# A change to a kernel

A Trainium2 kernel in raw Bass. Each change is traced through the code before it is run; then its result is given, and at the end why.

## The inputs

The reference program's inputs, by name, type and shape:

~~~text
x: float32 [32, 64, 128]
ctx_1024: float32 [32, 1601, 128]
mask_BxS2_bk0: bool [32, 1601]
L0_xattn_ln_x_g: float32 [128]
L0_xattn_ln_x_b: float32 [128]
L0_xattn_ln_l_g: float32 [128]
L0_xattn_ln_l_b: float32 [128]
L0_xattn_Wq: float32 [128, 1024]
L0_xattn_Wkv: float32 [128, 2048]
L0_xattn_Wout: float32 [1024, 128]
L0_xattn_ln_o_g: float32 [128]
L0_xattn_ln_o_b: float32 [128]
L0_attn_Wq: float32 [128, 128]
L0_attn_bq: float32 [128]
L0_attn_Wk: float32 [128, 128]
L0_attn_bk: float32 [128]
L0_attn_Wv: float32 [128, 128]
L0_attn_bv: float32 [128]
L0_attn_Wo: float32 [128, 128]
L0_attn_bo: float32 [128]
L0_attn_slopes: float32 [16]
L0_ffn_clip_x: float32 [1]
L0_ffn_clip_down: float32 [1]
L0_ffn_w_gate: float32 [352, 128]
L0_ffn_w_up: float32 [352, 128]
L0_ffn_w_down: float32 [128, 352]
~~~

## The kernel

This version passes the check below. Parts that the changes do not touch are left out, as marked.

~~~python
import collections
from contextlib import ExitStack
import numpy as np
import concourse.bass as bass
from concourse import mybir
F32 = mybir.dt.float32
F16 = mybir.dt.float16
BF16 = mybir.dt.bfloat16
U8 = mybir.dt.uint8
I32 = mybir.dt.int32
I8 = mybir.dt.int8
ALU = mybir.AluOpType
ACT = mybir.ActivationFunctionType
AX = mybir.AxisListType
B, M, N, D, H, E = 32, 64, 1601, 128, 16, 64
HQ = H * M
PAIRS = B // 2
P = 128
HALF = HQ // 2
LAG = 2
# ... lines 21 to 26 left out
FPAD = 384
# ... lines 28 to 41 left out
class Plan:
    def __init__(self, first, split, at):
        self.own = False
# ... lines 45 to 55 left out
        self.STEPS = len(self.steps)
# ... lines 57 to 62 left out
        odd, inner = self.of_batch(1, at["ODD"]), self.of_queries(at["NEXT"]) + self.of_batch(0, at["EVEN"])
# ... lines 64 to 96 left out
    def rows(self, t):
        tile, half = self.steps[t]
        return P if half is None or tile > 1 else (M, self.TAIL)[tile]
# ... lines 100 to 105 left out
WHOLE = Plan(0, ({0}, {0}), dict(
    STATS={14: (0, 5), 15: (5, 9), 16: (9, 13)}, AGGR=17, RSTD=18, XHAT=20, MASK=21,
    START=dict(QP=[-3, -3], QC=[-2, -2], QL=[-1, -1], T=[0.5, 1.5, 2.5, 3.5], MAX=[11 + m // 3 + 0.5 * (m % 3 > 0) for m in range(32)], MT=23),
    ODD=dict(T=[0.5, 1.5, 2.5, 3.5], MAX=[11 + m // 3 + 0.5 * (m % 3 > 0) for m in range(32)], MT=23),
    NEXT=dict(QP=[5.5, 6.5], QC=[24.5, 26.5], QL=[33.5, 35.5]),
    EVEN=dict(T=[28.5, 29.5, 30.5, 31.5], MAX=[39 + m // 3 + 0.5 * (m % 3 > 0) for m in range(32)], MT=51), XV={8: (0, 3), 9: (3, 6), 10: (6, 9), 11: (9, 11), 12: (11, 13)},
    RDEN=(8, 8),
    MOVE=28, ST1=[10, 11, 14, 15], YN=[13, 17], XB=18, ST2=19, M0=21, P0=21, X1=22, X1B=23, M1=22, P1=23, XH=24, XHT=25, XHT_OUT=26, QKV=27, QKV_OUT=28,
    VBLK=29, KEXP=30, SC=34, ALIBI=[35, 37], SMAX=37, SHIFT=38, EXP=40, PT=[41, 43], PT_OUT=[42, 44],
    PV=45, CX=47, CXT=48, CXT_OUT=49, WO=50, X2=51, P2=51, XF=53))
WINDOW = Plan(N - 400, ({0, 1, 2, 3, 4}, {0, 1, 2, 3, 4}), dict(
    STATS={4: (0, 4)}, AGGR=4, RSTD=5, XHAT=6, MASK=7,
    START=dict(QP=[-3, -3], QC=[-2, -2], QL=[-1, -1], T=[-2.5], MAX=[1, 1, 2, 2, 3, 3, 4, 4], MT=5),
    ODD=dict(T=[0], MAX=[2.5, 3, 3, 3.5, 4, 4, 4.5, 5], MT=6), AHEAD=[15.5],
    NEXT=dict(QP=[0, 0.5], QC=[1.5, 6.5], QL=[8.5, 9.5]),
    EVEN=dict(T=[7.5], MAX=[10.5, 11, 11, 11.5, 12, 12, 12.5, 13], MT=14), XV={2: (0, 4)},
    RDEN=(3, 7), MOVE=11, ST1=[3, 4, 5, 6], YN=[6, 7], XB=8, ST2=8, M0=9, P0=9, X1=10, X1B=17, M1=10, P1=11,
    XH=12, XHT=13, XHT_OUT=13, QKV=14, QKV_OUT=14, VBLK=15, KEXP=16, SC=17, ALIBI=[18, 20], SMAX=22, SHIFT=23, EXP=24,
    PT=[24, 25], PT_OUT=[24, 25], PV=26, CX=27, CXT=28, CXT_OUT=28, WO=29, X2=30, P2=31, XF=31))
class Drain:
    def __init__(self, own, at):
# ... lines 127 to 138 stand in the diff
    es = ExitStack()
    with es:
        sb = lambda name, shape, dt: es.enter_context(nc.sbuf_tensor(name, shape, dt))
        def happened(value):
# ... lines 143 to 158 left out
        s_last_den = es.enter_context(nc.semaphore("last_den"))
        s_last_rden = es.enter_context(nc.semaphore("last_rden"))
# ... lines 161 to 189 left out
        s_ffn_done = es.enter_context(nc.semaphore("ffn_done"))
# ... lines 191 to 206 left out
        s_latents_moved = es.enter_context(nc.semaphore("latents_moved"))
# ... lines 208 to 246 left out
        s_uc_copied = es.enter_context(nc.semaphore("uc_copied"))
        s_ul_copied = es.enter_context(nc.semaphore("ul_copied"))
        s_st1_done = es.enter_context(nc.semaphore("st1_done"))
# ... lines 250 to 309 left out
        wvF = sb("wvF", [P, 2, HQ], F32)
        wout_sb = sb("wout_sb", [P, 8, D], F32)
# ... lines 312 to 335 left out
        z_c = words(0, 2, HQ)
        z_l = words(2048, 2, HQ)
        u_first = words(4096, HQ)
        rdenb = words(5120, 8, 2 * M)
        y_n = words(6144, 8, 2 * M)
# ... lines 341 to 393 left out
        fwT = sb("fwT", [P, 2, FPAD], BF16)
# ... lines 395 to 415 left out
        sel = sb("sel", [P, E], F32)
# ... lines 417 to 419 left out
        bank = [es.enter_context(nc.psum_tensor(f"bank{k}", [P, 512], F32)) for k in range(8)]
        ubank, sbank, jbank, abank = bank[0:2], bank[2:4], bank[4:6], bank[6:8]
# ... lines 422 to 429 left out
        def setup_bank(kind, k):
            return bank[SETUP_BANK[kind, k]]
        LATE_JOBS = sorted(((kind, k) for kind in ("wv", "lt", "aw") for k, at in enumerate(LATE[kind]) if at is not None),
                           key=lambda j: LATE[j[0]][j[1]])
        LATE_BY_ACT = ("wv", "aw")
        def late_made(kind, k):
            return LATE_JOBS.index((kind, k)) + 1
        def late_bank(kind, k):
            return abank[LATE_JOBS.index((kind, k)) % 2]
        def late_done(kind, k):
            by_act = kind in LATE_BY_ACT
            count = sum((j in LATE_BY_ACT) == by_act for j, _ in LATE_JOBS[:late_made(kind, k)])
            return (s_late_act if by_act else s_late_dve), count
# ... lines 443 to 445 left out
        def ffn_at(t):
            return [(n, kind, k) for n, (kind, k) in enumerate(FFN_JOBS) if FFN[kind][k] == t]
        block_of = lambda j: slice(4 * j, 4 * j + 4)
        def heads_of(t, half, odd):
            at = HALF * odd + 256 * half
            return t[:, :, at:at + 256]
        by_batch = lambda bk: bk[:, :].rearrange("p (k c) -> p k c", k=2)
        def banks_of(plan, i, job):
            return [bank[(job.first + c) % 8] if i is None else jbank[(plan.IN_START + (0 if isinstance(i, int) and i == 0 else plan.IN_FIRST) + job.first + c) % 2] for c in range(job.banks)]
        def slot_of(plan, k, t):
            return (k * plan.STEPS + t) % RING
        def background(plan, i, since, s, tail):
            for back in range(2):
                if since > back:
                    tail(plan, i - 1 - back, s + back * 2 * plan.STEPS)
        def drain_pairs(plan, tail, first, end):
            for s in range(first, end):
                if plan is WINDOW:
                    tail(BEFORE_LAST, PAIRS - 2, s)
                tail(LAST_PAIR, PAIRS - 1, s)
        def tail_banks(plan):
            return jbank if plan.own else abank
# ... lines 468 to 474 stand in the diff
        def on_dve(m):
            return m + 1 - on_pool(m)
        block = es.enter_context(nc.Block())
        @block.sync
        def _(sp):
# ... lines 480 to 503 left out
            def den_rows(b, par, pair):
                sp.wait_ge(s_ul_copied, 2 * b + 2)
                sp.wait_ge(s_uc_copied, 2 * b + 2)
                if happened(b):
                    sp.wait_ge(s_rden_ready, b)
                sp.dma_start(dcol[:, 0, :], z_c[127:128, par, :]).then_inc(s_den_col, 16)
                if par == 0:
                    sp.wait_ge(s_latents_moved, pair + 1)
                sp.dma_start(dcol[:, 1, :], z_l[127:128, par, :]).then_inc(s_den_col, 16)
# ... lines 513 to 517 left out
            def rden_spread(b, par):
                sp.wait_ge(s_den_stored, 16 * b + 16)
                row = den_dram[par, :].rearrange("(h c q) -> h c q", h=2, q=M)
                for odd in range(2):
                    sp.dma_start(rdenb[E * odd:E * odd + E, :, M * par:M * par + M], row[odd].partition_broadcast(E)).then_inc(s_den_loaded, 16)
# ... lines 523 to 541 left out
            def load_ffn():
                sp.wait_ge(s_qk_moved[1], 32 * PAIRS - 32)
# ... lines 544 to 547 left out
            def attention(plan):
# ... lines 549 to 551 left out
                sp.dma_start(lat[:, 4:PAIRS, :], x_pairs[:, 4:PAIRS, :]).then_inc(s_in_lat_rest, 16)
# ... lines 553 to 557 left out
                sp.dma_start(wout_sb[:, :, :], wout.rearrange("(c p) n -> p c n", p=P)).then_inc(s_in_wout, 16)
# ... lines 559 to 633 left out
        def _(pool):
# ... lines 635 to 719 left out
            def tail(plan, p, s):
# ... lines 721 to 747 left out
            def attention(plan):
# ... lines 749 to 763 left out
                def body(i, since, last):
                    for s in range(2 * plan.STEPS):
# ... lines 766 to 774 left out
                        background(plan, i, since, s, tail)
                        if since < 2:
                            late_weights(s + 2 * plan.STEPS * since)
                body(0, 0, False)
                body(1, 1, False)
                with pool.Fori(2, PAIRS - 1) as i:
                    body(i, 2, False)
                body(PAIRS - 1, 2, True)
# ... lines 783 to 789 stand in the diff
            with pool.If(pool.value_load(early_flag[0:1, 0:1], min_val=0, max_val=1) == 0):
# ... lines 791 to 797 stand in the diff
            for j in range(4):
                pool.wait_ge(s_h8_ready, j + 1)
                part = slice(512 * j, 512 * j + 512)
                g.tensor_copy(hq[:, 2, part], h8[:, 2, part]).then_inc(s_hq_ready, 1)
            for j in range(2):
# ... lines 803 to 805 left out
        def _(act):
            a = nc.scalar
            act.dma_start(mask8[:, :], mask).then_inc(s_in_mask, 16)
            for n, w in enumerate((lnl_g, lnl_b, lnx_g, lnx_b)):
# ... lines 810 to 820 left out
            for m, gain, k, shift in ((3, "gl", 1, cols["bl"]), (0, "gx", 0, None), (1, "gl", 1, fold_col[:, 2:3]), (2, "gx", 0, cols["bx"])):
                width = P if shift is None else P - 1
                op = a.activation(fold_map[:, m, 0:width], ident[:, 0:width], ACT.Identity, scale=cols[gain], bias=fold_col[:, k:k + 1])
                if shift is not None:
# ... lines 825 to 831 left out
            def setup(plan):
                for kind, k in SETUP:
# ... lines 834 to 836 left out
                    if kind == "mask":
                        view = lambda r, c0, c1: bk[0:r, c0 * B:c1 * B].rearrange("p (c b) -> p b c", b=B)
                        tail = P if plan.PAIRED else plan.TAIL
# ... lines 840 to 844 left out
                    if kind == "wq":
                        a.activation(wq_h[:, HALF * k:HALF * k + HALF], bk[:, :], ACT.Copy, scale=Q_IN).then_inc(s_wq_hi, 1)
# ... lines 847 to 850 left out
            def late_weights(s):
# ... lines 852 to 857 left out
                for kind, k in late_at(s):
# ... lines 859 to 861 left out
                    if kind == "wv":
                        a.activation(wvF[:, k // 2, HALF * (k % 2):HALF * (k % 2) + HALF], bk[:, :], ACT.Copy).then_inc(s_late_act, 1)
# ... lines 864 to 867 left out
            def prep(plan, i, last, t):
                n = 0 if i is None else i + 1
                for job in plan.jobs(i, last):
# ... lines 871 to 880 left out
                    if job.kind == "QC":
# ... lines 882 to 884 left out
                        for odd in range(2):
                            dst = heads_of(qkc_h if i is None else qkn_h, job.index, odd)
                            a.activation(dst, by_batch(both[odd]), ACT.Identity, bias=ident[:, 127:128]).then_inc(s_qk_hi, 1)
                    if job.kind == "QL":
                        for odd in range(2):
                            a.activation(heads_of(qkl_h, job.index, odd), by_batch(both[odd]), ACT.Copy).then_inc(s_qk_hi, 1)
            def probs(plan, i, k, t, part):
# ... lines 892 to 894 left out
                if part == 1:
                    if (k, t) in plan.SPLIT:
# ... lines 897 to 899 left out
                        a.activation(p_all[0:r, (plan.halves_made(0, k, t) - 1) % 2, :], sbank[t % SRING][0:r, :], ACT.Exp, bias=bias).then_inc(s_probs_ready, 1)
# ... lines 901 to 908 left out
                else:
                    a.activation(p32[0:r, slot, :], sbank[t % SRING][0:r, :], ACT.Exp, bias=bias).then_inc(s_probs_ready, 1)
            def copy_context_part(plan, b, pair, k, h):
# ... lines 912 to 914 left out
                a.activation(z_c[:, k, HALF * h:HALF * h + HALF], ubank[h][:, :], ACT.Copy).then_inc(s_uc_copied, 1)
            def copy_latents_part(plan, b, pair, k, h):
                act.wait_ge(s_values_done, b * plan.STEPS + min(h + 1, plan.LAT))
                if k == 0 and happened(pair):
                    act.wait_ge(s_latents_moved, pair)
                dst = u_first if k == 0 else z_l[:, 1, :]
                a.activation(dst[:, HALF * h:HALF * h + HALF], ubank[h][:, :], ACT.Copy).then_inc(s_ul_copied, 1)
            def move_latents(p):
                act.wait_ge(s_ul_copied, 4 * p + 2)
                if happened(2 * p):
                    act.wait_ge(s_yn_done, 2 * p)
                a.activation(z_l[:, 0, :], u_first, ACT.Copy).then_inc(s_latents_moved, 1)
# ... lines 927 to 931 left out
            def drained(plan, p, s):
                self_exp(plan, p, s)
                tail(plan, p, s)
            def tail(plan, p, s):
# ... lines 936 to 966 left out
            def attention(plan):
# ... lines 968 to 1000 left out
                drain_pairs(plan, drained, 0, 12)
# ... lines 1002 to 1006 left out
            drain_pairs(None, drained, 12, DRAIN_STEPS)
# ... lines 1008 to 1015 left out
            for m in range(12):
                c = m % 3
                act.wait_ge(s_gate_made, m + 1)
                if m in POOL_TILES:
                    if on_pool(m) > 1:
                        act.wait_ge(s_h_pool, on_pool(m) - 1)
                    a.activation(pool_sil, bank[2 + m % 3][:, :], ACT.Silu, scale=sgu[:, 0, c:c + 1]).then_inc(s_silu_ready, 1)
                    act.wait_ge(s_up_made, m + 1)
                    a.activation(pool_up, up_bank[m % 3][:, :], ACT.Identity, scale=sgu[:, 1, c:c + 1]).then_inc(s_up_copied, 1)
                else:
                    if on_dve(m) > 2:
                        act.wait_ge(s_h_ready, on_dve(m) - 2)
                    a.activation(sil[:, on_dve(m) % 2, :], bank[2 + m % 3][:, :], ACT.Silu, scale=sgu[:, 0, c:c + 1]).then_inc(s_silu_ready, 1)
            for j in range(4):
                act.wait_ge(s_h8_ready, j + 1)
                part = slice(512 * j, 512 * j + 512)
                a.activation(hq[:, 0:2, part], h8[:, 0:2, part], ACT.Copy).then_inc(s_hq_act, 1)
        @block.tensor
        def _(pe):
            mm = nc.tensor.matmul
# ... lines 1036 to 1042 left out
            for k in range(2):
                mm(setup_bank("wq", k)[:, :], fold_map[:, 3, :], wq_sb[:, HALF * k:HALF * k + HALF], start=True, stop=True).then_inc(s_setup_made, 1)
# ... lines 1045 to 1085 left out
            def ffn_weights(plan, t):
                for n, kind, k in ffn_at(t):
                    bk = jbank[n % 2]
                    if n < 2:
                        pe.wait_ge(s_jobs_taken, plan.base(PAIRS - 1) + sum(j.banks for j in plan.LAST))
                    else:
                        pe.wait_ge(s_ffn_done, n - 1)
# ... lines 1093 to 1108 left out
            def make(plan, i, last, job):
# ... lines 1110 to 1123 left out
                if job.kind == "QP":
# ... lines 1125 to 1130 left out
                    for c in range(4 * job.index, 4 * job.index + 4):
                        to, heads = bk[:, (c % 4) * P:(c % 4) * P + P], slice(c * P, c * P + P)
# ... lines 1133 to 1135 left out
                if job.kind in ("QC", "QL"):
                    cl = ("QC", "QL").index(job.kind)
                    if i is None:
                        pe.wait_ge(s_setup_dve, setup_done("wk", 2 * cl + 1))
                        pe.wait_ge(s_mask_made, 1)
                    pe.wait_ge(s_jobs_taken, plan.through(i, last, "QP", None, job.index))
                    for c in range(4 * job.index, 4 * job.index + 4):
                        to = slice((c % 4) * M, (c % 4) * M + M)
# ... lines 1144 to 1147 left out
                if job.kind == "MAX":
                    hq_tile, part = divmod(job.index, plan.PARTS)
# ... lines 1150 to 1156 left out
                    col = slice(hq_tile * P, hq_tile * P + P)
# ... lines 1158 to 1198 left out
            def values(plan, i, k, t):
# ... lines 1200 to 1210 left out
                if tile == 0 and happened(2 * b - 1 + max(halves)):
                    pe.wait_ge(s_uc_copied, 2 * b - 1 + max(halves))
                if tile == 1:
                    pe.wait_ge(s_ul_copied, 2 * b + max(halves) + 1)
                    pe.wait_ge(s_xv_ready, b + 1)
                r = M if half is None else plan.rows(t)
                parts = [(ubank[hf], slice(r * hf, r * hf + r) if half is None else slice(0, r)) for hf in halves]
                c = plan.chunk(tile)
                last = tile in (0, plan.TILES - 1)
                if split:
                    halves_of = lt[:, k, :, :] if tile == 0 else xv_halves[:, k, c, :, :]
                    for n, (row, prob) in enumerate(((1, 0), (0, 0), (0, 1))):
                        for bk, at in parts:
                            op = mm(bk[:, :], halves_of[at, row, :], p_halves[at, slot, prob, :], start=tile < 2 and n == 0, stop=last and n == 2)
                else:
                    for bk, at in parts:
                        op = mm(bk[:, :], xv[at, k, c, :], p32[at, slot, :], start=tile < 2, stop=last)
                op.then_inc(s_values_done, 1)
            def before_self_scores(plan, p, s):
                if s == plan.at["SC"]:
                    pe.wait_ge(s_kexp_ready, p + 1)
                    if plan.own:
                        pe.wait_ge(s_qk_ready, p + 1)
                    if not plan.own:
# ... lines 1235 to 1237 left out
            def transposed_group(m):
                to = (*ubank, *abank)[m]
                if m < 2:
                    pe.wait_ge(s_uc_copied, 2 * B)
                    pe.wait_ge(s_ul_copied, 2 * B)
                if m >= 2:
                    pe.wait_ge(s_x2_ready, PAIRS - 1)
                for c in range(4):
                    pair = 4 * m + c
# ... lines 1247 to 1263 stand in the diff
                        pe.wait_ge(s_latents_moved, p + 1)
                        if not happened(p):
                            pe.wait_ge(*late_done("lt", 2))
                        if happened(p) and not plan.own:
                            pe.wait_ge(s_self_scores, 2 * p - 1)
                    if q == 2 and happened(p) and not plan.own:
                        pe.wait_ge(s_self_scores, 2 * p)
                        if at["X2"] < 2 * plan.STEPS:
                            pe.wait_ge(s_x2_ready, p)
                    for c in (2 * q, 2 * q + 1):
                        for cl, z in enumerate((z_c, z_l)):
                            for odd in range(2):
                                head, col = (2 * c + odd) * E, HALF * odd + c * M
                                op = mm((one, two)[q // 2][E * odd:E * odd + E, (c % 4) * P:(c % 4) * P + P], wvF[:, cl, head:head + E],
                                        z[:, :, col:col + M], start=cl == 0, stop=cl == 1)
                    if q in (1, 3):
                        op.then_inc(s_st1_done, 1)
                if plan.own:
                    for m in (m for m in range(3) if XFT_AT[m] == s):
                        transposed_group(m)
                for g in (g for g in range(2) if plan.own and at["ST2"][g] == s):
                    pe.wait_ge(s_yn_done, 2 * p + g + 1)
                    for c in range(4 * g, 4 * g + 4):
                        op = mm(sbank[1][:, 0:D], y_n[:, c, :], wout_sb[:, c, :], start=c == 0, stop=c == 7)
                    if g == 1:
                        op.then_inc(s_attn_a, 1)
                if s == at["ST2"]:
                    pe.wait_ge(s_yn_done, 2 * p + 2)
                    pe.wait_ge(s_in_wout, 16)
                    for c in range(8):
                        op = mm(one[:, 0:D], y_n[:, c, :], wout_sb[:, c, :], start=c == 0, stop=c == 7)
                    op.then_inc(s_attn_a, 1)
                if s == at["XHT"]:
                    pe.wait_ge(s_xh_ready, p + 1)
                    nc.tensor.transpose(one[:, 0:P], xh[:, :], ident[:, :]).then_inc(s_attn_a, 1)
                if s == at["QKV"]:
                    pe.wait_ge(s_xhT_ready, p + 1)
                    mm(one[:, 0:P], awT[:, 0, :], xhT[:, :], start=True, stop=True)
                    op = mm(two[:, 0:P] if plan.own else one[:, P:2 * P], awT[:, 1, :], xhT[:, :], start=True, stop=True)
                    if plan.own:
                        op.then_inc(s_last_key, 1)
                    for k in range(2):
                        for half in range(2):
                            op = mm((sbank[0] if plan.own else one)[64 * half:64 * half + 64, (2 + k) * P:(3 + k) * P], xhT[:, k * M:k * M + M], awT[:, 2, :], start=True, stop=True)
                    op.then_inc(s_attn_a, 1)
                if s == at["SC"]:
                    for hf in range(2):
                        rws = slice(64 * hf, 64 * hf + 64)
                        for k in range(2):
                            op = mm(scores_banks(plan)[hf][64 * k:64 * k + 64, :], qT[rws, k * M:k * M + M], kexp[rws, k, :, :], start=True, stop=True)
                        op.then_inc(s_attn_b, 1)
                for m in (m for m in range(2) if s in at["PT"] and at["PT"][m] == s):
# ... lines 1316 to 1322 stand in the diff
                        op = nc.tensor.transpose(probs_bank(plan, m)[:, c * P:c * P + P], tsc[:, 2 * hp:2 * hp + 2, :].rearrange("p h k -> p (h k)"), ident[:, :])
                    op.then_inc(s_attn_b, 1)
                for g in (g for g in range(2) if plan.own and at["PV"][g] == s):
                    pe.wait_ge(s_pT_ready, 2 * p + g + 1)
                    pe.wait_ge(s_vblk_ready, p + 1)
                    for hp in range(4 * g, 4 * g + 4):
                        for k in range(2):
                            op = mm(two[64 * k:64 * k + 64, 18 * hp:18 * hp + 18], pT[:, hp, k * M:k * M + M], vblk[:, k, hp, :], start=True, stop=True)
                    if g == 1:
                        op.then_inc(s_attn_b, 1)
                if s == at["PV"]:
                    pe.wait_ge(s_pT_ready, 2 * p + 2)
                    pe.wait_ge(s_vblk_ready, p + 1)
                    for k in range(2):
                        for hp in range(8):
                            op = mm(two[64 * k:64 * k + 64, 18 * hp:18 * hp + 18], pT[:, hp, k * M:k * M + M], vblk[:, k, hp, :], start=True, stop=True)
                    op.then_inc(s_attn_b, 1)
                if s == at["CXT"]:
                    pe.wait_ge(s_cx_ready, p + 1)
                    nc.tensor.transpose(two[:, 0:P], cx[:, :], ident[:, :]).then_inc(s_attn_b, 1)
# ... lines 1343 to 1351 stand in the diff
                    prep(plan, None, False, t)
                    prep(plan, None, False, t + 0.5)
                def body(i, since, last):
                    for s in range(2 * plan.STEPS):
                        k, t = divmod(s, plan.STEPS)
# ... lines 1357 to 1360 left out
                        if t >= LAG:
                            values(plan, i, k, t - LAG)
                        elif since or k == 1:
                            values(plan, i - 1 + k, 1 - k, t - LAG + plan.STEPS)
                        prep(plan, i, last, s + 0.5)
                        background(plan, i, since, s, tail)
# ... lines 1367 to 1370 left out
                body(0, 0, False)
                body(1, 1, False)
                pe.wait_ge(*late_done("lt", 3))
                with pe.Fori(2, PAIRS - 1) as i:
                    body(i, 2, False)
# ... lines 1376 to 1383 stand in the diff
            with pe.If(pe.value_load(early_flag[0:1, 0:1], min_val=0, max_val=1) == 0):
                attention(WINDOW)
            with pe.Else():
                attention(WHOLE)
            drain_pairs(None, drained, 12, DRAIN_STEPS)
            pe.wait_ge(s_uc_copied, 2 * B)
            transposed_group(3)
            pe.wait_ge(s_amax_ready, 1)
# ... lines 1392 to 1397 stand in the diff
                rows = slice(P * c, P * c + P)
                if c == 0:
                    pe.wait_ge(s_xqT_ready, tg + 1)
                if happened(m - 2):
                    pe.wait_ge(s_silu_ready, m - 2)
                if m - 3 in POOL_TILES:
                    pe.wait_ge(s_up_copied, on_pool(m - 3))
                elif m >= 3:
# ... lines 1406 to 1415 stand in the diff
                for c4 in range(4):
                    for c, (f0, n) in enumerate(FC):
                        at = (4 * j + c4) * P
                        op = mm(bank[(0, 1, 2, 3)[j]][:, c4 * D:c4 * D + D], hq[0:n, c, at:at + P], fwdT[0:n, c, :], start=c == 0, stop=c == 2)
                op.then_inc(s_down_made, 1)
        @block.vector
        def _(dve):
            v = nc.vector
            def link(op):
                link.count += 1
                op.then_inc(s_dve_link, 1)
                dve.wait_ge(s_dve_link, link.count)
            link.count = 0
# ... lines 1429 to 1461 left out
            def setup(plan):
                latents_centred(0)
                for kind, k in SETUP_LO:
# ... lines 1465 to 1472 left out
                    if kind == "wk":
                        dve.wait_ge(s_wk_hi, k + 1)
                        part = slice(4 * (k % 2), 4 * (k % 2) + 4)
# ... lines 1476 to 1509 left out
            def ffn_weights(t):
# ... lines 1511 to 1528 left out
                for n, kind, k in ffn_at(t):
                    bk = jbank[n % 2]
                    dve.wait_ge(s_ffn_made, n + 1)
                    if kind == "fw":
                        v.tensor_copy(fwT[:, k, 0:FF], bk[:, :].bitcast(BF16)[:, 0:FF]).then_inc(s_ffn_done, 1)
                    if kind == "fwd":
                        v.tensor_copy(fwdT[:, 0:2, :].rearrange("p c d -> p (c d)"), bk[:, :].bitcast(BF16)[:, 0:2 * P])
                        v.tensor_copy(fwdT[0:96, 2, :], bk[0:96, :].bitcast(BF16)[:, 2 * P:3 * P]).then_inc(s_ffn_done, 1)
                    if kind == "wd":
                        v.tensor_copy(wdrow[:, :], bk[:, 0:D]).then_inc(s_ffn_done, 1)
# ... lines 1539 to 1557 left out
            def prep(plan, i, last, t):
                n = 0 if i is None else i + 1
                for job in plan.jobs(i, last):
# ... lines 1561 to 1571 left out
                    if job.kind == "QP":
                        dve.wait_ge(s_qk_hi, n * QJOBS + QP_HI[job.index])
                        part = lambda q: q[:, 4 * job.index:4 * job.index + 4, :].rearrange("p c t -> p (c t)")
                        v.scalar_tensor_tensor(part(q_l), bk[:, :], Q_OUT, part(q_h), ALU.mult, ALU.subtract).then_inc(s_jobs_taken, 1)
                    if job.kind == "QC":
                        for odd in range(2):
                            dve.wait_ge(s_qk_hi, n * QJOBS + QC_HI[job.index] + odd)
                            hi, lo = (qkc_h, qkc_l) if i is None else (qkn_h, qkn_l)
                            v.scalar_tensor_tensor(heads_of(lo, job.index, odd), by_batch(both[odd]), ident[:, 127:128], heads_of(hi, job.index, odd), ALU.add, ALU.subtract).then_inc(s_jobs_taken, 1)
                    if job.kind == "QL":
                        for odd in range(2):
                            dve.wait_ge(s_qk_hi, n * QJOBS + QL_HI[job.index] + odd)
                            v.tensor_tensor(heads_of(qkl_l, job.index, odd), by_batch(both[odd]), heads_of(qkl_h, job.index, odd), ALU.subtract).then_inc(s_jobs_taken, 1)
                    if job.kind == "MAX":
                        hq_tile, part = divmod(job.index, plan.PARTS)
                        width = 512 if part < plan.PARTS - 1 else plan.KEYS - 512 * part + M
                        v.tensor_reduce(mx[:, hq_tile, part:part + 1], bk[:, 0:width], AX.X, ALU.max).then_inc(s_jobs_taken, 1)
# ... lines 1589 to 1597 left out
            def normalise(plan, b, k, t):
                if t == plan.at["RDEN"][k]:
# ... lines 1600 to 1604 left out
                    v.reciprocal(rcol[:, :], rcol[:, :]).then_inc(s_rden_ready, 1)
# ... lines 1606 to 1611 left out
            def self_context(plan, p, s):
                at, two = plan.at, tail_banks(plan)[1]
                if s == at["CX"]:
                    dve.wait_ge(s_attn_b, p * 7 + 5)
                    src = two[:, 0:8 * 18].rearrange("p (a b e) -> p a b e", b=2, e=AE + 1)
                    v.reciprocal(sden[:, :, :].unsqueeze(3), src[:, :, :, AE:AE + 1]).then_inc(s_sden_ready, 1)
# ... lines 1618 to 1620 left out
            def drained(plan, p, s):
                self_context(plan, p, s)
                tail(plan, p, s)
                final(plan, p, s)
            def tail(plan, p, s):
# ... lines 1626 to 1632 stand in the diff
                    if plan.own:
                        dve.wait_ge(s_den_loaded, 64 * p + 32)
                    else:
                        dve.wait_ge(s_den_loaded, 64 * p + 64)
                    if plan.own:
                        dve.wait_ge(s_last_rden, g + 1)
                    v.tensor_tensor(y_n[:, 4 * g:4 * g + 4, :].rearrange("p c t -> p (c t)"), (one, two)[g][:, :],
                                    rdenb[:, 4 * g:4 * g + 4, :].rearrange("p c t -> p (c t)"), ALU.mult).then_inc(s_yn_done, 1)
                projected = sbank[1][:, 0:D] if plan.own else one[:, 0:D]
                if s == at["M0"]:
                    dve.wait_ge(s_attn_a, p * 3 + 1)
                    moments(projected, 0).then_inc(s_moments_a, 1)
                if s == at["X1"]:
                    dve.wait_ge(s_moments_a, p * 2 + 1)
                    v.scalar_tensor_tensor(t1[:, :], projected, smv[:, 0, 0:1], rows["go"][:, :], ALU.subtract, ALU.mult).then_inc(s_x1_link, 1)
                    dve.wait_ge(s_rstd_a, p * 2 + 1)
                    dve.wait_ge(s_xb_ready, p + 1)
                    dve.wait_ge(s_x1_link, p + 1)
                    v.scalar_tensor_tensor(x1[:, :], t1[:, :], srs[:, 0:1], xb[:, :], ALU.mult, ALU.add).then_inc(s_x1_ready, 1)
                if s == at["M1"]:
                    dve.wait_ge(s_x1_ready, p + 1)
                    moments(x1[:, :], 1).then_inc(s_moments_a, 1)
                if s == at["XH"]:
                    dve.wait_ge(s_rstd_a, p * 2 + 2)
                    centred(xh[:, :], x1[:, :], 1).then_inc(s_xh_ready, 1)
                if s == at["VBLK"]:
                    dve.wait_ge(s_qk_ready, p + 1)
                    if plan.own:
                        dve.wait_ge(s_attn_a, p * 3 + 3)
                    for half in range(2):
                        rws = slice(64 * half, 64 * half + 64)
                        for k in range(2):
                            src = (sbank[0] if plan.own else one)[rws, (2 + k) * P:(3 + k) * P].rearrange("p (a b e) -> p a b e", b=2, e=AE)[:, :, half, :]
# ... lines 1666 to 1668 left out
                if plan.own and s == at["KEXP"]:
# ... lines 1670 to 1675 left out
                for hf in (hf for hf in range(2) if s in at["ALIBI"] and at["ALIBI"][hf] == s):
# ... lines 1677 to 1679 left out
                    if plan.own:
                        part, top = tsc[:, 8 * hf:8 * hf + 8, :], smax[:, 8 * hf:8 * hf + 8]
                        dve.wait_ge(s_self_scores, 2 * p + 1 + hf)
                        v.tensor_reduce(top, part, AX.X, ALU.max).then_inc(s_smax_ready, 1)
                        dve.wait_ge(s_smax_ready, p + 1 + hf)
                        v.tensor_tensor(part, part, top.unsqueeze(2).to_broadcast([P, AH // 2, M]), ALU.subtract).then_inc(s_tsc_shifted, 1)
# ... lines 1686 to 1688 left out
                if s == at["X2"]:
                    dve.wait_ge(s_attn_b, p * 7 + 7)
                    dve.wait_ge(s_x1b_ready, p + 1)
                    v.tensor_tensor(x2[:, :], two[:, 0:D], x1b[:, :], ALU.add).then_inc(s_x2_ready, 1)
# ... lines 1693 to 1702 left out
            def attention(plan):
# ... lines 1704 to 1712 left out
                def body(i, since, last):
                    for s in range(2 * plan.STEPS):
# ... lines 1715 to 1726 left out
                        background(plan, i, since, s, tail)
# ... lines 1728 to 1732 left out
                        if last:
                            ffn_weights(s - plan.STEPS + WINDOW.STEPS)
                body(0, 0, False)
                body(1, 1, False)
# ... lines 1737 to 1743 stand in the diff
                attention(WINDOW)
# ... lines 1745 to 1751 stand in the diff
            v.tensor_reduce(fst[0:1, 1:2], bank[0][0:1, 0:P], AX.X, ALU.max).then_inc(s_xmax_one, 1)
            dve.wait_ge(s_xmax_ready, 1)
            link(v.tensor_scalar(fst[:, 2:3], bank[0][:, P:P + 1], sig[:, 0:1], 1.0 / QMAX, ALU.mult, ALU.mult))
            v.reciprocal(fst[:, 3:4], fst[:, 2:3]).then_inc(s_xscale_ready, 1)
            dve.wait_ge(s_xscale_ready, 1)
            dve.wait_ge(s_groups_out, 2)
            def quantised(m):
                part = slice(512 * m, 512 * m + 512)
                if m == 0:
                    link(v.tensor_scalar(xq32[:, part], xfT[:, part], fst[:, 3:4], MAGIC, ALU.mult, ALU.add))
                else:
                    dve.wait_ge(s_x_raised, m)
                link(v.tensor_scalar(xqT[:, part], xq32[:, part], MAGIC, QMAX, ALU.subtract, ALU.min))
                v.tensor_scalar(xqT[:, part], xqT[:, part], -QMAX - 1.0, None, ALU.max).then_inc(s_xqT_ready, 1)
# ... lines 1766 to 1789 left out
            v.tensor_reduce(fst[0:1, 5:6], bank[0][0:1, 0:P], AX.X, ALU.max).then_inc(s_hmax_one, 1)
            dve.wait_ge(s_hgmax_ready, 1)
            link(v.tensor_scalar(fst[:, 6:7], bank[0][:, P:P + 1], sig[:, 1:2], 1.0 / QMAX, ALU.mult, ALU.mult))
            v.reciprocal(fst[:, 7:8], fst[:, 6:7]).then_inc(s_hscale_ready, 1)
            dve.wait_ge(s_hscale_ready, 1)
            for j in range(4):
                part = slice(512 * j, 512 * j + 512)
                v.tensor_scalar(h8[:, :, part], hT[:, :, part], fst[:, 7:8], None, ALU.mult).then_inc(s_h8_ready, 1)
                if j == 0:
                    link(v.tensor_scalar(wdrow[:, :], wdrow[:, :], fst[:, 6:7], None, ALU.mult))
            for j in range(4):
                dve.wait_ge(s_down_made, j + 1)
                y = yout[:, j, :].rearrange("p (a d) -> p a d", a=4)
                v.tensor_tensor(y, bank[j][:, :].rearrange("p (a d) -> p a d", a=4), wdrow[:, :].unsqueeze(1).to_broadcast([P, 4, D]), ALU.mult).then_inc(s_y_scaled, 1)
# ... lines 1804 to 1822 left out
~~~

## The check

Each version is built for the chip and then run in the instruction-level simulator with its race detector on. The run must end, and the outputs must be finite and agree with the reference within bounds. A version can fail by a data race, a semaphore race, a deadlock, NaN or inf, wrong values, a read of memory that it has not written, or a refusal by the build. The simulator fills memory that was never written with NaN and refuses most reads of bytes that still belong to an earlier tile.

## Change 1, to the kernel above

~~~diff
--- before.py
+++ after.py
@@ -127,12 +127,12 @@
         self.own, self.at, self.STEPS = own, collections.defaultdict(lambda: -1, at), WINDOW.STEPS
 NEVER = dict(ST1=[], YN=[], ALIBI=[], PT=[], PT_OUT=[])
 BEFORE_LAST = Drain(False, dict(
-    NEVER, X1B=1, SC=-2, ALIBI=[1, 1], SMAX=1, SHIFT=2, EXP=2, PT=[5, 5], PT_OUT=[5, 5], PV=6, CX=8, CXT=9, CXT_OUT=9, WO=10, X2=11, P2=12, XF=14))
+    NEVER, X1B=1, SC=-2, ALIBI=[1, 1], SMAX=1, SHIFT=2, EXP=2, PT=[5, 5], PT_OUT=[5, 5], PV=6, CX=8, CXT=9, CXT_OUT=9, WO=10, X2=14, P2=15, XF=16))
 LAST_PAIR = Drain(True, dict(
-    XB=1, DEN=0, ST1=[1, 1, 1, 1], RDEN=[1, 2], YN=[1, 2], ST2=[3, 4], M0=5, P0=5, X1=6, M1=6, P1=6, XH=7, XHT=7, XHT_OUT=7, QKV=8, QKV_OUT=8,
-    KEXP=9, VBLK=10, SC=11, ALIBI=[12, 13], X1B=13, HALF_EXP=[12, 14], PT=[13, 14], PT_OUT=[13, 15],
+    XB=1, DEN=0, ST1=[], RDEN=[1, 2], YN=[1, 2], ST2=[3, 4], M0=5, P0=5, X1=6, M1=6, P1=6, XH=7, XHT=7, XHT_OUT=7, QKV=8, QKV_OUT=8,
+    KEXP=9, VBLK=10, SC=11, ALIBI=[12, 13], X1B=13, HALF_EXP=[12, 13], PT=[13, 14], PT_OUT=[14, 15],
     PV=[15, 16], CX=17, CXT=18, CXT_OUT=18, WO=19, X2=20, P2=20, XF=21))
-XFT_AT, XFT_OUT = [2, 2, 12], [2, 2]
+XFT_AT, XFT_OUT = [5, 5, 17], [5, 5]
 DRAIN_STEPS = 22
 def program(nc, x, ctx, mask, lnx_g, lnx_b, lnl_g, lnl_b, wq, wkv, wout, lno_g, lno_b,
             a_wq, a_bq, a_wk, a_bk, a_wv, a_bv, a_wo, a_bo, slopes, clip_x, clip_d, w_gate, w_up, w_down, out):
@@ -468,7 +468,7 @@
         def scores_banks(plan):
             return ubank if plan.own else abank
         def probs_bank(plan, m):
-            return sbank[m] if plan.own else abank[1]
+            return sbank[m] if plan.own else abank[m] if plan is BEFORE_LAST else abank[1]
         POOL_TILES = (1, 4, 7)
         def on_pool(m):
             return sum(n <= m for n in POOL_TILES)
@@ -783,7 +783,7 @@
                 if plan is WINDOW:
                     spread_keys(PAIRS - 2)
                 low_probs(plan, PAIRS - 1, 1, plan.STEPS - 1)
-                drain_pairs(plan, tail, 0, 14)
+                drain_pairs(plan, tail, 0, 16)
             pool.wait_ge(s_consts, 1)
             latents_rstd(0)
             pool.wait_ge(s_early_ready, 1)
@@ -791,7 +791,7 @@
                 attention(WINDOW)
             with pool.Else():
                 attention(WHOLE)
-            drain_pairs(None, tail, 14, DRAIN_STEPS)
+            drain_pairs(None, tail, 16, DRAIN_STEPS)
             for m in POOL_TILES:
                 pool.wait_ge(s_up_copied, on_pool(m))
                 g.tensor_tensor(hT[:, m % 3, 512 * (m // 3):512 * (m // 3) + 512], pool_up, pool_sil, ALU.mult).then_inc(s_h_pool, 1)
@@ -1247,17 +1247,34 @@
                     pe.wait_ge(s_pair_done, pair + 1)
                     op = nc.tensor.transpose(to[:, c * P:c * P + P], xf_all[:, pair, :], ident[:, :])
                 op.then_inc(s_groups_made, 1)
+            def heads_of(p, g, k):
+                for c in range(4 * g, 4 * g + 4):
+                    for cl, z in enumerate((z_c, z_l)):
+                        for odd in range(2):
+                            head, col = (2 * c + odd) * E, HALF * odd + c * M
+                            op = mm(jbank[g][E * odd:E * odd + E, (c % 4) * P + k * M:(c % 4) * P + k * M + M], wvF[:, cl, head:head + E],
+                                    z[:, k, col:col + M], start=cl == 0, stop=cl == 1)
+                return op
+            def even_heads(p, g):
+                pe.wait_ge(s_ffn_done, 4)
+                pe.wait_ge(s_uc_copied, 4 * p + 2)
+                pe.wait_ge(s_ul_copied, 4 * p + 2)
+                pe.wait_ge(s_latents_moved, p + 1)
+                heads_of(p, g, 0)
             def tail(plan, p, s):
                 at = plan.at
                 one, two = tail_banks(plan)
                 if plan.own and s == at["DEN"]:
-                    pe.wait_ge(s_ffn_done, 4)
                     pe.wait_ge(s_uc_copied, 4 * p + 4)
                     pe.wait_ge(s_ul_copied, 4 * p + 4)
-                    for cl, z in enumerate((z_c, z_l)):
-                        for odd in range(2):
-                            op = mm(sbank[0][E * odd:E * odd + E, :], sel[:, :], z[:, 1, HALF * odd:HALF * odd + HALF], start=cl == 0, stop=cl == 1)
-                    op.then_inc(s_last_den, 1)
+                    for g in range(2):
+                        part = slice(HALF // 2 * g, HALF // 2 * g + HALF // 2)
+                        for cl, z in enumerate((z_c, z_l)):
+                            for odd in range(2):
+                                op = mm(sbank[0][E * odd:E * odd + E, part], sel[:, :], z[:, 1, HALF * odd + part.start:HALF * odd + part.stop], start=cl == 0, stop=cl == 1)
+                        op.then_inc(s_last_den, 1)
+                    for g in range(2):
+                        heads_of(p, g, 1).then_inc(s_st1_done, 1)
                 for q in (q for q in range(4) if s in at["ST1"] and at["ST1"][q] == s):
                     if q == 0:
                         pe.wait_ge(s_uc_copied, 4 * p + 4)
@@ -1316,7 +1333,7 @@
                     if m == 0 and at["PT"][0] >= 2 * plan.STEPS:
                         pe.wait_ge(s_yn_done, 2 * p + 4)
                     pe.wait_ge(s_sprobs_ready, p + 1 + (m if plan.own else 0))
-                    if m == 1 and not plan.own:
+                    if m == 1 and not plan.own and plan is not BEFORE_LAST:
                         pe.wait_ge(s_pT_ready, 2 * p + 1)
                     for c in range(4):
                         hp = 4 * m + c
@@ -1343,9 +1360,14 @@
                 if s == at["WO"]:
                     pe.wait_ge(s_cxT_ready, p + 1)
                     mm(two[:, 0:P], cxT[:, :], awT[:, 3, :], start=True, stop=True).then_inc(s_attn_b, 1)
+            def keep_busy(count, to):
+                for _ in range(count):
+                    mm(to[:, :], fwT[:, 0, 0:P], fwT[:, :, :].rearrange("p a f -> p (a f)")[:, 0:512], start=True, stop=True)
             def drained(plan, p, s):
                 before_self_scores(plan, p, s)
                 tail(plan, p, s)
+                if plan.own:
+                    keep_busy({12: 10, 17: 2, 19: 10}.get(s, 0), sbank[1])
             def attention(plan):
                 setup(plan)
                 for t in range(-3, plan.STEPS):
@@ -1376,8 +1398,11 @@
                 body(PAIRS - 1, 2, True)
                 for t in range(plan.STEPS - LAG, plan.STEPS):
                     values(plan, PAIRS - 1, 1, t)
+                    if t == plan.STEPS - LAG:
+                        even_heads(PAIRS - 1, 0)
                     if plan is WINDOW and t == plan.STEPS - LAG:
                         drained(BEFORE_LAST, PAIRS - 2, BEFORE_LAST.at["SC"])
+                even_heads(PAIRS - 1, 1)
                 pe.wait_ge(s_probs_ready, B * plan.STEPS)
                 drain_pairs(plan, drained, 0, 12)
             pe.wait_ge(s_early_ready, 1)
@@ -1392,6 +1417,7 @@
             nc.tensor.transpose(bank[0][0:1, 0:P], fst[:, 0:1], ident[:, :]).then_inc(s_xmax_row, 1)
             pe.wait_ge(s_xmax_one, 1)
             mm(bank[0][:, P:P + 1], ones[0:1, :], fst[0:1, 1:2], start=True, stop=True).then_inc(s_xmax_ready, 1)
+            keep_busy(6, bank[2])
             pe.wait_ge(s_x2_ready, PAIRS)
             for m in range(12):
                 tg, c = divmod(m, 3)
@@ -1406,10 +1432,12 @@
                     pe.wait_ge(s_h_ready, on_dve(m - 3))
                 mm(bank[2 + m % 3][:, :], fwT[:, 0, rows], xqT[:, 512 * tg:512 * tg + 512], start=True, stop=True).then_inc(s_gate_made, 1)
                 mm(up_bank[m % 3][:, :], fwT[:, 1, rows], xqT[:, 512 * tg:512 * tg + 512], start=True, stop=True).then_inc(s_up_made, 1)
+            keep_busy(14, abank[0])
             pe.wait_ge(s_hmax_ready, 1)
             nc.tensor.transpose(bank[0][0:1, 0:P], fst[:, 4:5], ident[:, :]).then_inc(s_hmax_row, 1)
             pe.wait_ge(s_hmax_one, 1)
             mm(bank[0][:, P:P + 1], ones[0:1, :], fst[0:1, 5:6], start=True, stop=True).then_inc(s_hgmax_ready, 1)
+            keep_busy(9, abank[0])
             for j in range(4):
                 pe.wait_ge(s_hq_ready, j + 1)
                 pe.wait_ge(s_hq_act, j + 1)
@@ -1626,7 +1654,7 @@
                 at = plan.at
                 one, two = tail_banks(plan)
                 for g in (g for g in range(2) if plan.own and at["RDEN"][g] == s):
-                    dve.wait_ge(s_last_den, 1)
+                    dve.wait_ge(s_last_den, g + 1)
                     v.reciprocal(rdenb[:, 4 * g:4 * g + 4, M:2 * M], sbank[0][:, 256 * g:256 * g + 256].rearrange("p (c q) -> p c q", c=4)).then_inc(s_last_rden, 1)
                 for g in (g for g in range(2) if s in at["YN"] and at["YN"][g] == s):
                     dve.wait_ge(s_st1_done, 2 * p + g + 1)
@@ -1737,7 +1765,7 @@
                 with dve.Fori(2, PAIRS - 1) as i:
                     body(i, 2, False)
                 body(PAIRS - 1, 2, True)
-                drain_pairs(plan, drained, 0, 15)
+                drain_pairs(plan, drained, 0, 17)
             dve.wait_ge(s_early_ready, 1)
             links = link.count
             with dve.If(dve.value_load(early_flag[0:1, 0:1], min_val=0, max_val=1) == 0):
@@ -1745,7 +1773,7 @@
             link.count = links
             with dve.Else():
                 attention(WHOLE)
-            drain_pairs(None, drained, 15, DRAIN_STEPS)
+            drain_pairs(None, drained, 17, DRAIN_STEPS)
             dve.wait_ge(s_pair_done, PAIRS)
             v.tensor_reduce(fst[:, 0:1], amax[:, :], AX.X, ALU.max).then_inc(s_amax_ready, 1)
             dve.wait_ge(s_xmax_row, 1)
~~~

### Trace

1. Diff, in order.
- Plan tables: BEFORE_LAST X2/P2/XF go 11/12/14 to 14/15/16. LAST_PAIR gets `ST1=[]`, HALF_EXP [12,13] and PT_OUT [14,15]. XFT_AT becomes [5,5,17] and XFT_OUT [5,5].
- `probs_bank`: BEFORE_LAST gets abank[m].
- Pool: drain split 14 to 16.
- PE: new `heads_of`, `even_heads`; DEN is split in two, with two increments of `s_last_den` and two of `s_st1_done`.
- PE: the `s_pT_ready` wait is dropped for BEFORE_LAST.
- PE: `keep_busy` on sbank[1], bank[2] and abank[0]; calls of `even_heads`.
- DVE: wait `s_last_den, g + 1`; drain split 15 to 17.

2. Drain ranges. In `drain_pairs`, BEFORE_LAST runs only where `plan is WINDOW`, inside each engine's first range. DVE's 0..16 covers X2=14 and XF=16. Pool's 0..15 covers P2=15. PE's 0..11 covers WO=10, its last printed BEFORE_LAST item. No printed step is lost. Whether ACT has an item at X2 is in left-out lines.

3. x1b. LAST_PAIR's X1B stays at 13, while BEFORE_LAST's X2, which reads `x1b[:, :]` on DVE, moves to 14. Before, X2=11 and P2=12 came ahead of X1B. Can the new write pass the old read? The writer of x1b and its waits are left out, so an explicit wait on `s_x2_ready` cannot be confirmed or excluded. This stays open and carries no verdict.

4. probs_bank for BEFORE_LAST. At step 5, m=0 writes abank[0] and m=1 writes abank[1]. Both held the scores. The line `pe.wait_ge(s_sprobs_ready, p + 1 + ...)` stands before each; BEFORE_LAST's probabilities come after both ALIBI reads at step 1. With separate banks, m=1 has no need of the first copy. PV writes `two` = abank[1] after `pe.wait_ge(s_pT_ready, 2 * p + 2)`, so both copies are out first. Sound as far as printed.

5. even_heads, p=15. Group 0 is issued after `values(..., STEPS - LAG)`. It waits `s_ffn_done` 4, `s_uc_copied` 62, `s_ul_copied` 62 and `s_latents_moved` 16. The FFN jobs used jbank[n % 2], and `s_ffn_done` covers their DVE reads. Those DVE jobs sit in DVE's last body, ahead of its drain, and nothing printed there waits for PE's final values. No cycle shows.

6. Accumulation in jbank. For c=0, k=0: cl=0 starts odd 0 on partitions 0..63 and odd 1 on 64..127, then cl=1 adds to both. These are different quadrants, so neither start clears the other's bits. The start for c=1 clears bits only after c=0 is complete, and the data stays. The later k=1 pass writes columns (c%4)*128+64 onward, leaving k=0's. Together they give the previous `z[:, :, col:col+M]` layout. Shapes: lhsT [128,64], rhs [128,64], out [64,64]. The values match.

7. DEN, by hand. p=15, HALF=512.
- g=0: `part` = 0:256. Four matmuls write `sbank[0][E * odd:E * odd + E, 0:256]`; the last increments `s_last_den` to 1.
- g=1: `part` = 256:512. Four more write the same bank on both partition halves, then raise it to 2.

PE has no wait between them. On DVE at step 1, g=0: `dve.wait_ge(s_last_den, g + 1)` is a wait for 1, then the reciprocal reads `sbank[0][:, 0:256]` over 128 partitions.

Is anything else making DVE wait for the second half? The printed lines have only that wait before the reciprocal; `s_den_loaded` and `s_st1_done` come later, at YN. Does PE wait for DVE before g=1? No wait stands inside the g loop.

8. Do disjoint columns excuse this? The Trainium skill's PSUM page says that a TensorE write and a VectorE read of one bank and quadrant at once collide even at disjoint columns, and that the hardware does not arbitrate. sbank[0] is one [P,512] F32 tensor, 2 KiB per partition, exactly one bank. Both sides cover all four quadrants. PE's queue order does not help, because MATMULs complete in order and the first increment fires while the next four are under way. The old code issued its single increment after all matmuls, so the read followed every write. The new count opens the window.

9. Second trip of the same pair. DVE at g=1 waits for 2 and then reads 256:512, after all writes. That half is ordered; only the g=0 read is exposed.

10. keep_busy on sbank[1] at 12, 17 and 19. The projection was read at steps 5 and 6; PE's XHT wait on `s_xh_ready` orders it. The m=1 probabilities are copied before PV's wait on `s_pT_ready` at 16, so 17 and 19 are behind that. PT m=1 at 14 overwrites with new data. Closed.

11. keep_busy on bank[2] and abank[0]. bank[2] precedes gate m=0, which starts afresh. abank[0] after m=11 would hit an unread up product only if `up_bank` contains bank 6; its definition is left out. The operand covers fwT's first 512 of 768 columns; gate matmuls already read columns 256:384, and `s_ffn_done` 4 precedes. The pad's writer is unseen.

12. XFT at 5 writes ubank after `s_uc_copied` and `s_ul_copied` reach 64. Group 2 at 17 waits `s_x2_ready` 15, set by DVE at step 14 without PE's step 17. No cycle is seen.

13. Weighing. The nearest finding is steps 7 and 8: the early `s_last_den` increment lets VectorE read sbank[0] while TensorE still writes it, with no order on any schedule. It lies on the common path of both plans. x1b in step 3 is a possible second race. Nothing printed suggests wrong arithmetic or deadlock. The forecast is a PSUM bank conflict, reported as a data race.

Verdict before the run: it fails with a data race (chance of passing: 22 in 100).

### Result

The version failed with a data race.

~~~text
PsumBankConflict: PSUM bank conflict (core 0): DVE READ(bank2) and the earlier PE WRITE(bank2) both use PSUM bank 2, partitions 0-31, and nothing orders them: the earlier instruction is PE instruction #5802 and engine DVE is only synchronized with PE instructions through #5799.
Prior Instruction I-5846 :  PE Matmult out=[dt.float32@bank2_set+256:[[512, 64], [1, 256]]] in=[dt.float32@arena_set+3328:[[14336, 128], [1, 256]], dt.float32@sel_set:[[64, 128], [1, 64]]] start_tensor_calc=False stop_tensor_calc=True tile_size=(128, 64) tile_position=(0, 0) 
Current Instruction I-10785 : DVE Reciprocal wait:S[last_den]>=1 out=[dt.float32@arena_set+5184:[[14336, 128], [128, 4], [1, 64]]] in=[dt.float32@bank2_set:[[512, 128], [1, 256]]]  update:S[last_rden]++1
~~~

## Trying a fix

Steps 7 and 8 found it. The PE write to bank2+256 from arena_set+3328 (`z_l`, odd 0) is #5802, third matmul of the g=1 four. The DVE Reciprocal of columns 0:256 waits only for `last_den` 1, hence through #5799. Separate banks keep the early read.

~~~diff
--- before.py
+++ after.py
@@ -1272,5 +1272,5 @@
                         for cl, z in enumerate((z_c, z_l)):
                             for odd in range(2):
-                                op = mm(sbank[0][E * odd:E * odd + E, part], sel[:, :], z[:, 1, HALF * odd + part.start:HALF * odd + part.stop], start=cl == 0, stop=cl == 1)
+                                op = mm((sbank[0], ubank[0])[g][E * odd:E * odd + E, part], sel[:, :], z[:, 1, HALF * odd + part.start:HALF * odd + part.stop], start=cl == 0, stop=cl == 1)
                         op.then_inc(s_last_den, 1)
                     for g in range(2):
@@ -1656,5 +1656,5 @@
                 for g in (g for g in range(2) if plan.own and at["RDEN"][g] == s):
                     dve.wait_ge(s_last_den, g + 1)
-                    v.reciprocal(rdenb[:, 4 * g:4 * g + 4, M:2 * M], sbank[0][:, 256 * g:256 * g + 256].rearrange("p (c q) -> p c q", c=4)).then_inc(s_last_rden, 1)
+                    v.reciprocal(rdenb[:, 4 * g:4 * g + 4, M:2 * M], (sbank[0], ubank[0])[g][:, 256 * g:256 * g + 256].rearrange("p (c q) -> p c q", c=4)).then_inc(s_last_rden, 1)
                 for g in (g for g in range(2) if s in at["YN"] and at["YN"][g] == s):
                     dve.wait_ge(s_st1_done, 2 * p + g + 1)
~~~

The g=0 read now has bank 2 to itself. `ubank[0]` is free after both copy counts reach 64. PE reuses it at step 5, after ST2 at step 4 waited for `s_yn_done` 32, which follows `s_last_rden` 2 and thus the g=1 read. Counts stay as they were. The risks are faults hidden so far: the unseen writer of `x1b`, and `keep_busy` on `abank[0]` if `up_bank` holds it. A pass is more likely than not. Chance of passing: 74 in 100.

The patched version passed the check.

The run confirms that the patched version passes the check; it was not run on a chip. The patch cures the fault: the second half is written and read in `ubank[0]`, and no wait or count is added. Both hunks, needed together, were tested together. The early g=0 read and the rest of the change stay; all that is given up is the DEN step leaving `ubank[0]` alone. The two doubts that the forecast names rest on left-out lines, and the pass settles them for the check only.

## Why change 1 failed

The rule that decides is in the message and in the Trainium skill's PSUM page: two engines on one bank and quadrant at once conflict even at disjoint columns. Before the change, the single increment followed every DEN matmul, which protected the read.

A run on a chip could go wrong (not run): that page reports error status 1004 and wrong data for colliding reads when the accesses overlap.

The trace in hindsight. The forecast was right. Step 7 decided it by following the increment to 1, and step 8 by applying the bank rule to disjoint columns. Step 9's limit to the g=0 read also holds, since 2 comes after every DEN matmul.

Steps 2, 3 and 11 rested partly on left-out lines. The lines behind the possible second race of step 3, X1B=13 against X2=14, are unchanged in the patched version. The simulator found nothing there, so that doubt closes for the check only. The same holds for `up_bank` and the `fwT` pad in step 11, and for the cycles considered in steps 5 and 12.

To carry over. When one semaphore increment after a group of matmuls is split into earlier ones, check whether later matmuls still write a PSUM bank and quadrant that the early waiter reads, whatever the columns. When a repair moves data to another bank, recheck that bank's earlier users and its next writer as well.
